# A change to a kernel

A Trainium2 kernel in raw Bass. Each change is traced through the code before it is run; then its result is given, and at the end why.

## The inputs

The reference program's inputs, by name, type and shape:

~~~text
x: float32 [16, 64, 512]
ctx_4096: float32 [16, 64, 512]
pos_BxS2: int32 [16, 64]
mask_BxSxS2_ik0: int32 [16, 64, 64]
L0_attn_mask: int32 [512, 512]
L0_attn_weight: float32 [512, 512]
L0_attn_bias: float32 [512]
L0_xattn_Wq: float32 [512, 4096]
L0_xattn_Wk: float32 [512, 1024]
L0_xattn_Wv: float32 [512, 1024]
L0_xattn_Wo: float32 [4096, 512]
L0_ffn_A: float32 [4, 16, 512]
L0_ffn_B: float32 [4, 512, 16]
L0_ffn_Wr: float32 [4, 512]
~~~

## The kernel

This version passes the check below. Parts that the changes do not touch are left out, as marked.

~~~python
from contextlib import ExitStack
import numpy as np
import concourse.bass as bass
from concourse import mybir
F32 = mybir.dt.float32
F32R = mybir.dt.float32r
I32 = mybir.dt.int32
ALU = mybir.AluOpType
ACT = mybir.ActivationFunctionType
AX = mybir.AxisListType
P = 128
HALF = P // 2
BLK = 32
# ... lines 14 to 19 left out
EXPERTS, RANK = 4, 16
ER = EXPERTS * RANK
# ... lines 22 to 29 left out
C_END = C_TRIL + EXPERTS * EXPERTS
C_ALL = C_END + MAX_POS // P * P
def shape_constants():
# ... lines 33 to 42 left out
    c[:, C_TRIL:C_END] = np.tril(np.ones((EXPERTS, EXPERTS), np.float32), -1).reshape(1, -1)
    return c
def decoder_layer(nc, x, ctx_in, pos, smask, w_mask, w_attn, bias, wq, wk, wv, wo, lora_a, lora_b, w_router,
                  consts, out):
    B, S, E = x.shape
    TOK = B * S
    TILES = TOK // P
    CH = E // P
    UTOK = BANK
    UTILES = UTOK // P
    UB = UTOK // S
    PAIRS = KV_HEADS // 2
    PW = 2 * HEAD_DIM
    HW = GROUP * HEAD_DIM
    UNITS = TOK // UTOK
    ROWS = BANK // BLK
    assert (B, S, E, UNITS, CH, GROUP) == (16, 64, 512, 2, 4, 4)
    SCORE_SCALE = 1.0 / float(np.sqrt(HEAD_DIM))
    x_rows = x.rearrange("b s e -> (b s) e")
    ctx_rows = ctx_in.rearrange("b s e -> (b s) e")
    out_rows = out.rearrange("b s e -> (b s) e")
    pos_row = pos.rearrange("b s -> (b s)")
    k_dram = nc.dram_tensor("k_scratch", (KV_HEADS, P, TOK), F32, kind="Internal").ap()
    v_dram = nc.dram_tensor("v_scratch", (KV_HEADS, P, TILES, HEAD_DIM), F32, kind="Internal").ap()
    with ExitStack() as stack:
        def sb(name, shape, dt=F32):
            return stack.enter_context(nc.sbuf_tensor(name, shape, dt))
        def sem(name):
            return stack.enter_context(nc.semaphore(name))
        bank = [stack.enter_context(nc.psum_tensor(f"bank{i}", [P, BANK], F32)) for i in range(8)]
        QK, SC, TR, WO = bank[0:2], bank[2:4], bank[4:6], bank[6:8]
# ... lines 74 to 80 stand in the diff
        FFN_GT = RING[0:2]
        FFN_Y = [RING[2], RING[3], SC[0], SC[1], RING[0], TR[0], TR[1], RING[2]]
        with ExitStack() as shared:
            k_rot, late_f32 = (shared.enter_context(nc.sbuf_tensor(n, shape, F32)) for n, shape in (
                ("k_rot", [P, KV_HEADS, TOK]), ("late_f32", [P, 10 * BANK])))
        k_split = sb("k_split", [P, KV_HEADS, TOK], F32R)
        late = sb("late", [P, 10 * BANK], F32R)
        con = sb("con", [P, C_END])
        ident = con[:, C_IDENT:C_BLOCKS]
        xnT_hi = sb("xnT_hi", [P, CH, TOK], F32R)
        xnT_lo = sb("xnT_lo", [P, CH, TOK], F32R)
        xacc = sb("xacc", [P, TILES, E])
        cosT = sb("cosT", [P, TOK])
        sinT = sb("sinT", [P, TOK])
        cap = sb("cap", [P, B // 2, 2, BLK])
        wide_hi = sb("wide_hi", [P, CH, TOK], F32R)
        wide_lo = sb("wide_lo", [P, CH, TOK], F32R)
        ctxT_hi, ctxT_lo = wide_hi, wide_lo
        wq_hi, wo_hi = wide_hi[:, :, 0:HW], wide_hi[:, :, HW:2 * HW]
        wq_lo, wo_lo = wide_lo[:, :, 0:HW], wide_lo[:, :, HW:2 * HW]
        mid_hi = sb("mid_hi", [P, GROUP * UTOK], F32R)
        mid_lo = sb("mid_lo", [P, GROUP * UTOK], F32R)
        half = CH * PW
        wk_hi, wk_lo = (m[:, 0:half].rearrange("p (c n) -> p c n", c=CH) for m in (mid_hi, mid_lo))
        wv_hi, wv_lo = (m[:, half:2 * half].rearrange("p (c n) -> p c n", c=CH) for m in (mid_hi, mid_lo))
        oT_hi, oT_lo = (m[:, :].rearrange("p (h t) -> p h t", h=GROUP) for m in (mid_hi, mid_lo))
        raw = sb("raw", [P, TILES, E])
# ... lines 108 to 121 stand in the diff
        y_scaled, ffn_xT = ffn[:, 0:UTILES, :], ffn[:, UTILES:2 * UTILES, :]
        gated = k_rot[:, 6, 0:UTILES * ER].rearrange("p (i n) -> p i n", i=UTILES)
        rope_tmp = sb("rope_tmp", [P, 4, UTOK])
        swapped, cos_part = rope_tmp[:, 0:2, :], rope_tmp[:, 2:4, :]
        pos_f = rope_tmp[:, 0:2, :].rearrange("p a b -> p (a b)")
        pos_i = rope_tmp[:, 2:4, :].rearrange("p a b -> p (a b)").bitcast(I32)
        gm_split = xnT_hi[:, 0, 0:UTOK]
        onehot = [m[:, :, UTOK:TOK] for m in (xnT_hi, xnT_lo)]
        turned = sb("turned", [P, 2, BANK])
        pT = sb("pT", [P, 2, BANK])
        v_now = sb("v_now", [P, TILES, HEAD_DIM])
        wT_hi, wT_lo = (late[:, n * CH * E:(n + 1) * CH * E].rearrange("p (c n) -> p c n", c=CH) for n in range(2))
        table = cap[:, :, :, :].rearrange("p b i k -> p (b i k)")
        xn1T_hi, xn1T_lo = late[:, 8 * BANK:9 * BANK], late[:, 9 * BANK:10 * BANK]
        table_hi, table_lo = xn1T_hi, xn1T_lo
        b_twice, b_low_twice = late[:, 0:E], late[:, E:2 * E]
        def pair(m):
# ... lines 139 to 155 left out
        X4_F32, X5_F32 = pair(k_rot[:, 4, :]), pair(k_rot[:, 3, :])
        B12_F32 = pair(k_rot[:, 5, :])
# ... lines 158 to 160 left out
        FIRST_SUM = {n: pair(k_rot[:, n, BANK:2 * BANK]) for n in (5, 6, 7)}
        arT = sb("arT", [P, CH, ER + EXPERTS])
# ... lines 163 to 168 left out
        block_sum = sb("block_sum", [P, CH, E // SPARSE_BLOCK])
        block_on = sb("block_on", [P, CH, E // SPARSE_BLOCK])
        half_max, other_max, row_max, half_sum, other_sum, row_sum, row_inv = (
            sb(n, [P, 2, ROWS]) for n in ("half_max", "other_max", "row_max", "half_sum", "other_sum", "row_sum", "row_inv"))
        logit = sb("logit", [P, UTILES, EXPERTS])
        cmp_gt = sb("cmp_gt", [P, UTILES, EXPERTS, EXPERTS])
        cmp_eq = sb("cmp_eq", [P, UTILES, EXPERTS, EXPERTS])
        g_rank = sb("g_rank", [P, UTILES, EXPERTS])
        g_exp = sb("g_exp", [P, UTILES, EXPERTS])
        g_sel = sb("g_sel", [P, UTILES, EXPERTS])
# ... lines 179 to 181 left out
        g_scale = sb("g_scale", [P, TILES])
        f_var = sb("f_var", [P, TILES])
        f_rstd = sb("f_rstd", [P, TILES])
        a_stats = sb("a_stats", [ER + EXPERTS, 6])
        a_mean = sb("a_mean", [ER + EXPERTS, 2])
        d_ident, d_con, d_pos, d_mask, d_w, d_bias, d_cap, d_small = (sem(n) for n in (
            "d_ident", "d_con", "d_pos", "d_mask", "d_w", "d_bias", "d_cap", "d_small"))
        d_ctx = [sem(f"d_ctx{i}") for i in range(TILES)]
        d_x = [sem(f"d_x{i}") for i in range(TILES)]
# ... lines 191 to 200 left out
        qk_filled, qk_act, qk_dve = sem("qk_filled"), sem("qk_act"), sem("qk_dve")
        block_filled, block_copied = sem("block_filled"), sem("block_copied")
        v_filled, v_copied = sem("v_filled"), sem("v_copied")
        tr_filled, tr_act, tr_dve = sem("tr_filled"), sem("tr_act"), sem("tr_dve")
# ... lines 205 to 211 left out
        small_turned, small_copied = sem("small_turned"), sem("small_copied")
        b_hi_done, b_split = sem("b_hi_done"), sem("b_split")
# ... lines 214 to 216 left out
        biased = sem("biased")
        rope_sin, rotated = sem("rope_sin"), sem("rotated")
        s_turned, capped, maxed, max_moved, max_full, shift_done = (sem(n) for n in (
            "s_turned", "capped", "maxed", "max_moved", "max_full", "shift_done"))
        exp_done, summed, sum_moved, sum_full, inverted, probs_ready = (sem(n) for n in (
            "exp_done", "summed", "sum_moved", "sum_full", "inverted", "probs_ready"))
        f_mg, f_logit, f_max, f_cmp, f_centred, f_exp, f_rank, f_chosen, f_sum, f_inv, f_scale, f_gated, f_gT, f_gT_hi, f_gT_lo, f_y, f_out, f_scaled, f_added, a_step = (
            sem(n) for n in ("f_mg", "f_logit", "f_max", "f_cmp", "f_centred", "f_exp", "f_rank", "f_chosen",
                             "f_sum", "f_inv", "f_scale", "f_gated", "f_gT", "f_gT_hi", "f_gT_lo", "f_y", "f_out", "f_scaled", "f_added", "a_step"))
        TR_W = TILES
        TR_SETUP = TR_W + CH
        TR_STAGE1 = TR_SETUP + 4 * PAIRS
        QK_K = UNITS
        QK_Q = QK_K + KV_HEADS * UNITS
        ADDED_1 = TILES
# ... lines 232 to 236 left out
        def v_bank(v):
            return SC[v % 2][:, :].rearrange("p (t g d) -> p t g d", t=2, g=2)
        def late_v_stage(v):
            return raw[:, TILES - 4 + v, :]
# ... lines 241 to 244 left out
        def q_bank(u, t, h):
            if isinstance(u, int) and u == 1:
                return (*QK, *SC)[h]
# ... lines 248 to 277 left out
        def o_bank(t, r, par):
            return TR[par] if r else ring(t, par)
# ... lines 280 to 286 left out
        def row_half(par):
            return slice(par * HALF, (par + 1) * HALF)
        block = stack.enter_context(nc.Block())
        @block.sync
        def _(sp):
            def load_ctx(n):
                sp.dma_start(raw[:, n, :], ctx_rows[n * P:(n + 1) * P, :]).then_inc(d_ctx[n], 16)
# ... lines 294 to 299 left out
            def load_wo(g, part):
                heads = slice(2 * part, 2 * part + 2)
# ... lines 302 to 304 left out
            for n in range(TILES):
# ... lines 306 to 330 left out
            sp.dma_start(bias_bc, bias.unsqueeze(0).broadcast_to([P, E])).then_inc(d_bias, 16)
# ... lines 332 to 337 left out
            for n in range(4, TILES):
# ... lines 339 to 342 left out
                for i in range(2):
                    sp.dma_start(cap[quad * BLK:(quad + 1) * BLK, :, i, :].bitcast(I32),
                                 mask_blocks[quad // 2, quad % 2, i]).then_inc(d_cap, 16)
            store_v(1, 0)
            store_v(1, 1)
            def keep_k(p, done):
                sp.wait_ge(rotated, QK_K + 4 * p + 4)
                sp.dma_start(k_dram[bass.ds(2 * p, 2)].rearrange("g p k -> p g k"),
                             k_rot[:, bass.ds(2 * p, 2), :]).then_inc(done, 16)
            keep_k(0, d_kept[0])
            with sp.Fori(1, PAIRS - 1) as p:
                next_wv(p)
                store_v(p, 2)
                next_wk(p)
                store_v(p, 3)
                store_v(p + 1, 0)
                store_v(p + 1, 1)
# ... lines 360 to 371 stand in the diff
                sp.dma_start(v_dram[2 * p:2 * p + 2, :, 2 * v:2 * v + 2, :].rearrange("g p t d -> p g (t d)"),
                             late_v_stage(v).rearrange("p (g n) -> p g n", g=2)).then_inc(d_stored[v % 2], 16)
            def load_v(g, first=False):
                if not first:
                    sp.wait_ge(o_filled, 4 * g)
                sp.dma_start(v_now[:, :, :], v_dram[bass.ds(g, 1)].rearrange("o k t d -> (o k) t d")).then_inc(d_v, 16)
            for n in range(2):
                sp.wait_ge(d_stored[n], 32 * PAIRS - 16)
            load_v(0, True)
            sp.wait_ge(tr_filled, TR_STAGE1)
            load_wo(0, 0)
            keep_k(PAIRS - 1, d_kept[1])
            def move_k(g):
                sp.wait_ge(scores_ready, 4 * g)
                sp.dma_start(k_now, k_dram[bass.ds(g, 1)].rearrange("o p k -> (o p) k")).then_inc(d_k, 16)
            def stage2(g, last=False):
                if not last:
                    wait_ready(sp, 3, g + 1)
                    load_wq(g + 2)
                move_k(g + 1)
                sp.wait_ge(wo_split, GROUP * (g + 1))
                load_wo(g + 1, 0)
                load_wo(g + 1, 1)
                load_v(g + 1)
            sp.wait_ge(wq_split, CH)
            load_wq(1)
            store_late_v(2)
            store_late_v(3)
            for n in range(2):
                sp.wait_ge(d_stored[n], 32 * PAIRS)
# ... lines 402 to 407 stand in the diff
            sp.wait_ge(wo_split, GROUP)
            load_wo(1, 0)
            load_wo(1, 1)
            load_v(1)
            sp.wait_ge(wq_split, 3 * CH)
            load_wq(3)
            move_k(2)
            sp.wait_ge(wo_split, GROUP * 2)
            load_wo(2, 0)
            load_wo(2, 1)
            load_v(2)
            with sp.Fori(2, KV_HEADS - 2) as g:
                stage2(g)
            stage2(KV_HEADS - 2, last=True)
            for n in range(TILES):
                sp.wait_ge(f_added if n < UTILES else f_out, n % UTILES + 1)
                sp.dma_start(out_rows[n * P:(n + 1) * P, :], xacc[:, n, :]).then_inc(d_out, 16)
            sp.wait_ge(d_out, 16 * TILES)
        @block.tensor
        def _(pe):
# ... lines 428 to 431 left out
            def transpose_tile(dst, rows, n=CH):
                for c in range(n):
                    t = pe.transpose(dst[:, c * P:(c + 1) * P], rows[:, c * P:(c + 1) * P], ident)
                return t
            def project_v(p, v, tiles=(0, 1), first=False):
                if 0 in tiles and (not isinstance(p, int) or 4 * p + v >= 2):
                    pe.wait_ge(v_copied, 4 * p + v - 1)
                for j in tiles:
                    tile = 2 * v + j
                    tok = slice(tile * P, (tile + 1) * P)
                    for c in range(CH):
                        if first and j == 0:
                            pe.wait_ge(wv0_split, c + 1)
                        m = mm3(SC[v % 2][:, j * PW:(j + 1) * PW], (ctxT_hi[:, c, tok], ctxT_lo[:, c, tok]),
# ... lines 446 to 449 left out
            def transpose_ctx(n):
                pe.wait_ge(d_ctx[n], 16)
                if n >= 6:
                    pe.wait_ge(tr_dve, n - 5)
                transpose_tile(CTX_T[n], raw[:, n, :]).then_inc(tr_filled, 1)
# ... lines 455 to 461 left out
            for n in range(TILES):
                transpose_ctx(n)
            pe.wait_ge(tr_dve, TILES)
            project_v(0, 0, first=True)
            project_v(0, 1)
            project_v(0, 2)
            pe.wait_ge(table_split, 1)
            rope_table(0)
            rope_table(1)
            pe.wait_ge(blocks_reduced, 1)
            pe.matmul(WO[0][:, 0:CH * (E // SPARSE_BLOCK)], con[:, C_BLOCKS:C_IOTA],
                      block_sum[:, :, :].rearrange("p c b -> p (c b)"), start=True, stop=True).then_inc(block_filled, 1)
            def transpose_w(c):
                pe.wait_ge(w_masked, 1)
                for r in range(CH):
                    m = pe.transpose(W_T[c][:, r * P:(r + 1) * P], w_rows[:, r, c * P:(c + 1) * P], ident)
                m.then_inc(tr_filled, 1)
# ... lines 479 to 485 stand in the diff
                m.then_inc(small_turned, 1)
                for c in range(CH):
                    m = pe.transpose(SMALL_T[1][0:ER, c * P:(c + 1) * P], b_rows[:, c, :], ident)
                m.then_inc(small_turned, 1)
            def project_k_tile(p, h, t, by_head=False):
                n, b = (2 * t + h, h) if by_head else (2 * h + t, t)
                pe.wait_ge(qk_dve, QK_K + 4 * p + n - 1)
                tok = slice(t * UTOK, (t + 1) * UTOK)
                col = slice(h * HEAD_DIM, (h + 1) * HEAD_DIM)
                for c in range(CH):
                    m = mm3(QK[b][:, :], (wk_hi[:, c, col], wk_lo[:, c, col]),
                            (ctxT_hi[:, c, tok], ctxT_lo[:, c, tok]), c == 0, c == CH - 1)
                m.then_inc(qk_filled, 1)
            def project_k(p, h):
                for t in range(UNITS):
                    project_k_tile(p, h, t)
            def project_k0(n):
                project_k_tile(0, n // 2, n % 2)
            def transpose_norm(p, second):
                for j in range(2):
                    k = 4 * p + 2 * second + j
                    pe.wait_ge(ln_out, 2 * (norm2_index(p) if second else norm1_index(p)) + j + 1)
                    pe.wait_ge(tr_dve, TR_W + j + 1 if isinstance(k, int) and k < 2 else TR_SETUP + k - 1)
                    transpose_tile(TR[j], (norm2 if second else norm1)[:, j, :]).then_inc(tr_filled, 1)
            def linear(p, j):
                pe.wait_ge(tr_dve, TR_SETUP + 4 * p + j + 1)
                hi, lo = xn1T_hi, xn1T_lo
                for c in range(CH):
                    cols = slice(c * P, (c + 1) * P)
# ... lines 515 to 555 left out
            def late_v(v):
                pe.wait_ge(shift_done, v - 1)
                for j in range(2):
                    tok = slice((2 * v + j) * P, (2 * v + j + 1) * P)
                    for c in range(CH):
                        m = mm3(TR[v % 2][:, j * PW:(j + 1) * PW], (ctxT_hi[:, c, tok], ctxT_lo[:, c, tok]),
                                (wv_hi[:, c, :], wv_lo[:, c, :]), c == 0, c == CH - 1)
                m.then_inc(v_filled, 1)
            def project_q(u, t, h, new_wq=None):
                tok = slice(t * UTOK, (t + 1) * UTOK)
                col = slice(h * HEAD_DIM, (h + 1) * HEAD_DIM)
# ... lines 567 to 579 left out
            def second_q(h):
                if h < 2:
                    pe.wait_ge(qk_dve, QK_Q + h + 1)
                else:
                    pe.wait_ge(s_turned, h - 1)
                project_q(1, 1, h)
            def scores(u, t):
                if not isinstance(u, int) or u > 0:
                    pe.wait_ge(s_turned, 2 * u)
                pe.wait_ge(rotated, QK_Q + GROUP * u + GROUP)
                for bp in range(UB // 2):
                    for par in range(2):
                        batch = 2 * bp + par
                        m = pe.matmul(SC[bp // 2][row_half(par), (bp % 2) * 256:(bp % 2 + 1) * 256],
# ... lines 594 to 597 left out
            def times_v(g, u, t, tiles_out=2):
# ... lines 599 to 601 left out
                for r in range(2):
# ... lines 603 to 605 left out
                    for i in range(2):
                        for par in range(2):
                            cols = slice(i * 256, (i + 1) * 256)
                            m = pe.matmul(o_bank(t, r, par)[:, cols], v_now[row_half(par), t * UTILES + 2 * r + i, :],
                                          pT[row_half(par), r, cols], start=True, stop=True)
                    m.then_inc(o_filled, 1)
            def project_out(u, i, dst):
                w_hi, w_lo = (wq_hi, wq_lo) if isinstance(u, int) and u >= LAST - 1 else (wo_hi, wo_lo)
                pe.wait_ge(o_lo, 4 * u + 2 * (i // 2) + 2)
                tok = slice(i * P, (i + 1) * P)
                for h in range(GROUP):
                    m = mm3(dst[:, :], (oT_hi[:, h, tok], oT_lo[:, h, tok]),
                            (w_hi[:, h, :], w_lo[:, h, :]), h == 0, h == GROUP - 1)
                m.then_inc(wo_filled, 1)
            def output_tile(g, u, t, i):
                pe.wait_ge(wo_split, GROUP * (g + 1))
                if not isinstance(u, int) or u < LAST - 1:
                    pe.wait_ge(qk_dve, QK_Q + GROUP * (u + 2) + i + 1)
                project_out(u, i, ring(1 - t, i))
            def unit(u, t, g_out, new_wq=None, first=False):
                scores(u, t)
# ... lines 627 to 632 stand in the diff
                if h < 2:
                    pe.wait_ge(qk_dve, QK_Q - 1 + h)
                else:
                    pe.wait_ge(x_added, ADDED_1 - 3 + h)
# ... lines 637 to 643 stand in the diff
                second_q(h)
            late_v(2)
            late_v(3)
            def multiply(i, j, dst, first=True, last=True):
                (w_hi, w_lo), (x_hi, x_lo) = W_OF[i], X_OF[i]
                col = slice(j * P, (j + 1) * P)
                for c in range(2):
                    m = mm3(dst[:, :], (w_hi[:, c, col], w_lo[:, c, col]), (x_hi[:, c, :], x_lo[:, c, :]),
                            first and c == 0, last and c == 1, goes_on=not (first and last))
                m.then_inc(FILLED[i][0], 1)
            def weights_of(i, g):
                wait_ready(pe, i, g)
                if i in X_PLACE:
                    pe.wait_ge(x_ready, X_PLACE[i])
            def m2(u, g):
                weights_of(2, g)
                for j in range(2):
                    pe.wait_ge(s_turned, 2 * u + j + 1)
                    multiply(2, j, SC[j])
# ... lines 663 to 687 left out
            def even_unit(g, last=False):
# ... lines 689 to 702 left out
                    pe.wait_ge(t1_added, t1_count(5, g + 1, j))
                    multiply(3, j, RING[j], first=False)
                if not last:
                    m2(u, g + 2)
                if last:
                    for i in range(UTILES):
                        if i >= 2:
                            pe.wait_ge(s_turned, 2 * u + i - 1)
                        project_out(u - 1, i, (*RING[2:4], *SC)[i])
                    return
                pe.wait_ge(t1_added, t1_count(3, g + 1, 0))
                project_out(u - 1, 0, RING[0])
                for j in range(2):
                    pe.wait_ge(c11_added, fast_count(g + 2, j))
                    project_out(u - 1, 1 + j, SC[j])
                pe.wait_ge(t1_added, t1_count(3, g + 1, 1))
                project_out(u - 1, 3, RING[1])
# ... lines 720 to 725 stand in the diff
            times_v(1, 3, 1)
            for h in range(GROUP):
                next_q(4, 0, h)
            output_tile(1, 3, 1, 0)
            output_tile(1, 3, 1, 1)
            weights_of(1, FIRST_FAST)
            for j in range(2):
                pe.wait_ge(qk_dve, QK_Q + GROUP * 5 + 3 + j)
                multiply(1, j, RING[2 + j], last=False)
            m2(4, FIRST_FAST)
            for i in range(2, UTILES):
                pe.wait_ge(x_added, ADDED_1 + UTILES * 3 + i - 1)
                project_out(3, i, RING[i - 2])
            with pe.Fori(2, KV_HEADS - 2) as g:
                odd_unit(g)
                pe.wait_ge(d_k, 16 * (g + 1))
                even_unit(g)
# ... lines 743 to 745 left out
            def ffn_transpose(*tiles):
                for n in tiles:
                    if n < 2:
                        pe.wait_ge(s_turned, 2 * LAST + 2)
# ... lines 750 to 753 left out
            def ffn_down(*tiles):
                for n in tiles:
# ... lines 756 to 759 left out
                    for c in range(CH):
                        m = pe.matmul(FFN_MG[n // UTILES][:, j * P:j * P + ER + EXPERTS],
                                      ffn_xT[:, j, c * P:(c + 1) * P], arT[:, c, :], start=(c == 0), stop=(c == CH - 1))
                    m.then_inc(f_mg, 1)
            def ffn_turn(t):
                pe.wait_ge(f_gated, t + 1)
                pe.wait_ge(x_added, ADDED_1 + UTILES * LAST + t + 1)
                for j in range(UTILES):
                    m = pe.transpose(FFN_GT[t][0:ER, j * P:(j + 1) * P], gated[:, j, :], ident)
                m.then_inc(f_gT, 1)
            def ffn_up(*tiles):
                for n in tiles:
                    pe.wait_ge(b_split, 2)
# ... lines 773 to 775 left out
                    if n == TILES - 1:
                        pe.wait_ge(f_scaled, 1)
                    j = n % UTILES
                    cols = slice(j * P, (j + 1) * P)
                    pe.matmul(FFN_Y[n][:, :], gm_split[:, cols], b_twice, start=True, stop=False)
                    pe.matmul(FFN_Y[n][:, :], gm_split[:, cols], b_low_twice, start=False, stop=True).then_inc(f_y, 1)
# ... lines 782 to 808 left out
        def _(act):
# ... lines 810 to 831 left out
            def cosines(t):
                act.wait_ge(qk_filled, t + 1)
                tok = slice(t * UTOK, (t + 1) * UTOK)
                copy(cosT[0:HALF, tok], QK[t][0:HALF, :])
                copy(cosT[HALF:P, tok], QK[t][0:HALF, :]).then_inc(qk_act, 1)
            for n in range(TILES):
# ... lines 838 to 851 left out
            copy(block_on[:, :, :].rearrange("p c b -> p (c b)"), WO[0][:, 0:CH * (E // SPARSE_BLOCK)]).then_inc(block_copied, 1)
# ... lines 853 to 856 left out
            def small_weights():
                act.wait_ge(small_turned, 1)
                copy(arT[:, :, :], bank_chunks(SMALL_T[0])[:, :, 0:ER + EXPERTS]).then_inc(small_copied, 1)
                act.wait_ge(small_turned, 2)
                copy(b_twice[0:ER, :], SMALL_T[1][0:ER, :])
                copy(b_twice[ER:P, :], SMALL_T[1][0:ER, :]).then_inc(b_hi_done, 1)
            def first_norm_hi(p, j):
                act.wait_ge(tr_filled, TR_SETUP + 4 * p + j + 1)
                if j:
                    act.wait_ge(wo_filled, 2 * p + 1)
                copy(xn1T_hi, TR[j][:, :]).then_inc(tr_act, 1)
# ... lines 868 to 871 left out
            def second_norm_hi(p):
                for j in range(2):
                    act.wait_ge(tr_filled, TR_SETUP + 4 * p + 2 + j + 1)
                    copy(tok_tile(xnT_hi, 2 * p + j), bank_chunks(TR[j])).then_inc(tr_act, 1)
# ... lines 876 to 878 left out
            def late_copy_v(v):
                act.wait_ge(v_filled, 4 * (PAIRS - 1) + v + 1)
                copy(late_v_stage(v).rearrange("p (g t d) -> p t g d", t=2, g=2),
                     TR[v % 2][:, :].rearrange("p (t g d) -> p t g d", t=2, g=2)).then_inc(v_copied, 1)
# ... lines 883 to 922 left out
            def round_wo(g):
                act.wait_ge(wo_filled, TILES * (g + 1))
# ... lines 925 to 930 left out
            def shift_halves(dst, src, j):
                part = slice(0, 2) if j is None else slice(j, j + 1)
# ... lines 933 to 945 left out
                    act.activation(turned[:, j, :], turned[:, j, :], ACT.Exp, scale=SCORE_SCALE).then_inc(exp_done, 1)
            def output_hi(u, t):
                for r in range(2):
                    act.wait_ge(o_filled, 2 * u + r + 1)
                    for par in range(2):
                        copy(o_view(oT_hi, r, par), o_rows(o_bank(t, r, par))).then_inc(o_hi, 1)
            def unit(u, t):
                swap_q(u + 1, 1 - t, 0)
                move_max(u)
                swap_q(u + 1, 1 - t, 1)
                exponentials(u)
                if u == 4:
                    round_weight(7, FIRST_FAST)
                    round_weight(6, FIRST_FAST)
                move_sum(u)
                swap_q(u + 1, 1 - t, 2)
                if u == 4:
# ... lines 963 to 968 stand in the diff
            swap_q(0, 0, 0)
            swap_q(0, 0, 1)
# ... lines 971 to 977 stand in the diff
            move_max(0, 1)
            exponentials(0, 0)
            swap_q(1, 1, 2)
            exponentials(0, 1)
            move_sum(0, 0)
            swap_q(1, 1, 3)
            move_sum(0, 1)
            late_copy_v(2)
            late_copy_v(3)
            def round_weight(i, g):
                if i in (1, 2, 4):
                    act.wait_ge(d_wq, 16 * g + 16)
                else:
                    wait_summed(act, i, g)
                if not is_first(g):
                    wait_filled(act, i, g - 1, 1)
                elif i in (1, 2, 4, 5):
# ... lines 995 to 1023 left out
            def round_wo_head(g, h):
                if h == 0:
                    act.wait_ge(wo_filled, TILES * (g + 1))
# ... lines 1027 to 1107 left out
            def ffn_gT_hi(t):
# ... lines 1109 to 1111 left out
                copy(gm_split[0:ER, :], FFN_GT[t][0:ER, :]).then_inc(f_gT_hi, 1)
# ... lines 1113 to 1134 left out
        def _(dve):
# ... lines 1136 to 1143 left out
            def lo_part(dst_lo, value, hi):
                return tt(dst_lo, value, hi.bitcast(F32), ALU.subtract)
            def carry_wait():
                dve.memset(tick[:, :], 0.0)
            def layernorm_stats(n, m, rows):
                carry_wait()
                for j in range(m):
                    dve.bn_stats(stats[:, j, :], rows(j)).then_inc(ln_stats, 1)
                dve.wait_ge(ln_stats, n + m)
                carry_wait()
                for j in range(m):
                    dve.bn_aggr(mean_var[:, j, :], stats[:, j, :]).then_inc(ln_aggr, 1)
# ... lines 1156 to 1158 left out
            def layernorm_apply(n, m, rows, dst):
                for j in range(m):
                    dve.wait_ge(ln_rstd, n + j + 1)
                    dve.tensor_scalar(dst(j), rows(j), mean_var[:, j, 0:1], rstd[:, j, :],
                                      ALU.subtract, ALU.mult).then_inc(ln_out, 1)
            def layernorm_pair(pair, rows, dst):
                layernorm_stats(2 * pair, 2, rows)
                layernorm_apply(2 * pair, 2, rows, dst)
# ... lines 1167 to 1174 left out
            def ctx_lo(n):
                dve.wait_ge(tr_act, n + 1)
                lo_part(tok_tile(ctxT_lo, n), bank_chunks(CTX_T[n]), tok_tile(ctxT_hi, n)).then_inc(tr_dve, 1)
            dve.memset(minus_half[:, :], -0.5).then_inc(const_set, 1)
            for n in range(TILES):
                ctx_lo(n)
            for c in range(CH):
                dve.wait_ge(wv0_hi_done, c + 1)
                lo_part(wv_lo[:, c, :], wv_raw[:, c, :], wv_hi[:, c, :]).then_inc(wv0_split, 1)
# ... lines 1184 to 1199 left out
            lo_part(table_lo, table, table_hi).then_inc(table_split, 1)
# ... lines 1201 to 1203 left out
            def sines(t):
                dve.wait_ge(qk_act, t + 1)
                tok = slice(t * UTOK, (t + 1) * UTOK)
# ... lines 1207 to 1215 left out
            def weight_lo(c):
                dve.wait_ge(tr_act, TR_W + c + 1)
                lo_part(wT_lo[:, c, :], W_T[c][:, :], wT_hi[:, c, :]).then_inc(tr_dve, 1)
            def rope(use, src, dst, t):
                b = use_parity(use)
                n = use[0] + use[1] - QK_K
                tok = slice(t * UTOK, (t + 1) * UTOK)
# ... lines 1223 to 1228 left out
            def rope_k(p, h, t, by_head=False):
                n, b = (2 * t + h, h) if by_head else (2 * h + t, t)
                dst = k_rot[:, bass.ds(2 * p + h, 1), t * UTOK:(t + 1) * UTOK].rearrange("p o k -> p (o k)")
                rope((QK_K + 4 * p, n), QK[b], by_batch(dst), t)
            def first_norm_lo(p, j):
                dve.wait_ge(tr_act, TR_SETUP + 4 * p + j + 1)
                lo_part(xn1T_lo, TR[j][:, :], xn1T_hi).then_inc(tr_dve, 1)
            def second_norm_lo(p):
                for j in range(2):
                    dve.wait_ge(tr_act, TR_SETUP + 4 * p + 2 + j + 1)
                    lo_part(tok_tile(xnT_lo, 2 * p + j), bank_chunks(TR[j]), tok_tile(xnT_hi, 2 * p + j)).then_inc(tr_dve, 1)
            def add_linear(p, j):
                rows = x_rows_of(p)(j)
                dve.wait_ge(biased, 2 * p + j + 1)
                dve.wait_ge(wo_filled, 2 * p + j + 1)
                tt(rows, rows, WO[j][:, :], ALU.add).then_inc(x_added, 1)
# ... lines 1245 to 1262 left out
            dve.wait_ge(tr_filled, TR_SETUP + 2)
# ... lines 1264 to 1270 left out
            for n in range(4, TILES):
                dve.wait_ge(d_x[n], 16)
            with dve.Fori(1, PAIRS - 1) as p:
                first_norm_lo(p, 0)
                dve.wait_ge(tr_filled, TR_SETUP + 4 * p + 2)
# ... lines 1276 to 1279 left out
                second_norm_stats(p)
                rope_k(p, 0, 0)
                second_norm_apply(p)
                rope_k(p, 0, 1)
                rope_k(p, 1, 0)
                second_norm_lo(p)
                rope_k(p, 1, 1)
            first_norm_lo(PAIRS - 1, 0)
            dve.wait_ge(d_cap, 16 * 2 * (P // BLK))
            dve.tensor_scalar(cap[:, :, :, :], cap[:, :, :, :].bitcast(I32), 0.0, NO_CAP, ALU.not_equal, ALU.mult).then_inc(cap_step, 1)
            dve.wait_ge(cap_step, 1)
            dve.tensor_scalar(cap[:, :, :, :], cap[:, :, :, :], MASK_FILL, None, ALU.add).then_inc(cap_step, 1)
            rope_k(PAIRS - 1, 0, 0, by_head=True)
            rope_k(PAIRS - 1, 1, 0, by_head=True)
            first_norm_lo(PAIRS - 1, 1)
            add_linear(PAIRS - 1, 0)
            rope_k(PAIRS - 1, 0, 1, by_head=True)
            rope_k(PAIRS - 1, 1, 1, by_head=True)
# ... lines 1298 to 1309 stand in the diff
                return a.unsqueeze(2).broadcast_to([P, ROWS, BLK])
            def turn_scores(u, j):
                if not isinstance(u, int) or u > 0:
# ... lines 1313 to 1320 stand in the diff
                dve.wait_ge(s_turned, 2 * u + j + 1)
                n = t * UTILES + 2 * j
                a = TR[j][:, :].rearrange("p (n h k) -> p n h k", n=2, h=GROUP)
                tt(a, a, cap[:, n:n + 2, :, :].rearrange("p n i k -> p n (i k)").unsqueeze(2)
                   .broadcast_to([P, 2, GROUP, S]), ALU.min).then_inc(capped, 1)
            def find_max(u, j):
                dve.wait_ge(capped, 2 * u + j + 1)
                dve.tensor_reduce(half_max[:, j, :], by_block(TR[j][:, :]), AX.X, ALU.max).then_inc(maxed, 1)
            def join_max(u, j=None):
                part, done, n = (slice(0, 2), 2, 2) if j is None else (slice(j, j + 1), j + 1, 1)
                dve.wait_ge(maxed, 2 * u + done)
                dve.wait_ge(max_moved, 2 * u + done)
                tt(row_max[:, part, :], half_max[:, part, :], other_max[:, part, :], ALU.max).then_inc(max_full, n)
            def shift(u, j):
                dve.wait_ge(max_full, 2 * u + j + 1)
                tt(by_block(turned[:, j, :]), by_block(TR[j][:, :]), spread(row_max[:, j, :]),
                   ALU.subtract).then_inc(shift_done, 1)
# ... lines 1338 to 1340 left out
            def join_sum(u, j=None):
                part, done, n = (slice(0, 2), 2, 2) if j is None else (slice(j, j + 1), j + 1, 1)
# ... lines 1343 to 1354 left out
            def output_lo(u, t, *halves):
                for r in halves or range(2):
                    for par in range(2):
                        dve.wait_ge(o_hi, 4 * u + 2 * r + par + 1)
                        lo_part(o_view(oT_lo, r, par), o_rows(o_bank(t, r, par)), o_view(oT_hi, r, par)).then_inc(o_lo, 1)
# ... lines 1360 to 1372 left out
            def add_output(u, t, i, src):
                dve.wait_ge(wo_filled, TILES + UTILES * u + i + 1)
                rows = xacc[:, t * UTILES + i, :]
                tt(rows, rows, src[:, :], ALU.add).then_inc(x_added, 1)
# ... lines 1377 to 1403 left out
            def add_c11(g, j):
                add_kept(2, g, j, SC[j], q_rot[0][:, :, j, :], (m1_kept, fast_count(g, j)), c11_added)
# ... lines 1406 to 1448 left out
            def even_unit(g, last=False):
# ... lines 1450 to 1480 left out
                if last:
                    turn_probs(u, 0)
                    turn_probs(u, 1)
                    for i in range(UTILES):
                        add_output(u - 1, 1, i, (*RING[2:4], *SC)[i])
                    return
                add_output(u - 1, 1, 0, RING[0])
                add_output(u - 1, 1, 1, SC[0])
                add_output(u - 1, 1, 2, SC[1])
# ... lines 1490 to 1492 left out
            def unit(u, t):
# ... lines 1494 to 1498 left out
                for j in range(2):
                    find_max(u, j)
                q_cos(u + 1, 1 - t, 0)
                join_max(u)
                shift(u, 0)
                shift(u, 1)
                q_cos(u + 1, 1 - t, 1)
                find_sum(u, 0)
                find_sum(u, 1)
                q_add(u + 1, 0)
                q_cos(u + 1, 1 - t, 2)
                join_sum(u)
                q_add(u + 1, 1)
                q_add(u + 1, 2)
                q_cos(u + 1, 1 - t, 3)
                add_output(u - 1, 1 - t, 0, ring(t, 0))
                q_add(u + 1, 3)
# ... lines 1516 to 1521 stand in the diff
                last_two = RING[0:2] if u == 4 else (ring(t, 2), ring(t, 3))
                add_output(u - 1, 1 - t, 2, last_two[0])
                add_output(u - 1, 1 - t, 3, last_two[1])
            for n in range(2):
                dve.wait_ge(d_stored[n], 32 * PAIRS - 16)
            dve.wait_ge(cap_step, 2)
            for h in range(GROUP):
                if h == 2:
# ... lines 1530 to 1538 stand in the diff
            unit(3, 1)
            unit(4, 0)
            with dve.Fori(2, KV_HEADS - 2) as g:
                odd_unit(g)
                even_unit(g)
            odd_unit(KV_HEADS - 2)
            even_unit(KV_HEADS - 2, last=True)
            def ffn_stats(*tiles):
                done = 4 * PAIRS + tiles[-1] + 1
                carry_wait()
                for j, n in enumerate(tiles):
                    dve.bn_stats(stats[:, j, :], xacc[:, n, :]).then_inc(ln_stats, 1)
                dve.wait_ge(ln_stats, done)
                carry_wait()
                for j in range(len(tiles)):
                    dve.bn_aggr(mean_var[:, j, :], stats[:, j, :]).then_inc(ln_aggr, 1)
                dve.wait_ge(ln_aggr, done)
                for j, n in enumerate(tiles):
                    dve.tensor_scalar(f_var[:, n:n + 1], mean_var[:, j, 1:2], EPS, None, ALU.add).then_inc(ln_var, 1)
            def ffn_gates(t):
                inner = FFN_MG[t][:, :].rearrange("p (i n) -> p i n", i=UTILES)
                def grid(a, axis):
                    return a.unsqueeze(axis).broadcast_to([P, UTILES, EXPERTS, EXPERTS])
# ... lines 1562 to 1566 left out
                tt(logits, inner[:, :, ER:ER + EXPERTS], rstds.unsqueeze(2).broadcast_to([P, UTILES, EXPERTS]),
# ... lines 1568 to 1572 left out
                tt(centred, logits, g_max[:, :].unsqueeze(2).broadcast_to([P, UTILES, EXPERTS]),
                   ALU.subtract).then_inc(f_centred, 1)
                tt(above, grid(logits, 2), grid(logits, 3), ALU.is_gt)
                dve.wait_ge(f_cmp, 3 * t + 1)
                tt(equal, equal, con[:, C_TRIL:C_END].rearrange("p (e f) -> p e f", e=EXPERTS).unsqueeze(1)
                   .broadcast_to([P, UTILES, EXPERTS, EXPERTS]), ALU.mult).then_inc(f_cmp, 1)
# ... lines 1579 to 1589 left out
                tt(gated.rearrange("p i (e r) -> p i e r", e=EXPERTS),
                   inner[:, :, 0:ER].rearrange("p i (e r) -> p i e r", e=EXPERTS),
                   chosen.unsqueeze(3).broadcast_to([P, UTILES, EXPERTS, RANK]), ALU.mult).then_inc(f_gated, 1)
# ... lines 1593 to 1598 left out
            def ffn_gT_lo(t):
                dve.wait_ge(f_gT_hi, t + 1)
                for i in range(2):
                    cols = slice(i * 2 * P, (i + 1) * 2 * P)
                    lo_part(gm_split[ER:P, cols], FFN_GT[t][0:ER, cols], gm_split[0:ER, cols]).then_inc(f_gT_lo, 1)
# ... lines 1604 to 1649 left out
            for n in range(UTILES, TILES):
                ffn_result(n)
        @block.gpsimd
        def _(pool):
            def lo_part(dst_lo, value, hi):
                return pool.tensor_tensor(dst_lo, value, hi.bitcast(F32), ALU.subtract)
# ... lines 1656 to 1661 left out
            def split_wk(p):
                pool.wait_ge(wk_hi_done, p + 1)
                lo_part(wk_lo, wk_raw, wk_hi).then_inc(wk_split, 1)
            def add_bias(p):
                for j in range(2):
                    pool.wait_ge(ln_out, 2 * norm1_index(p) + j + 1)
                    rows = xacc[:, bass.ds(2 * p + j, 1), :].rearrange("p o e -> p (o e)")
                    pool.tensor_tensor(rows, rows, bias_bc, ALU.add).then_inc(biased, 1)
            def split_wv(p):
                pool.wait_ge(wv_hi_done, p)
                lo_part(wv_lo, wv_raw, wv_hi).then_inc(wv_split, 1)
# ... lines 1673 to 1677 left out
            pool.tensor_tensor(w_blocks, w_blocks, block_sum[:, :, :].rearrange("p c b -> p (c b)").unsqueeze(2)
                               .broadcast_to([P, CH * (E // SPARSE_BLOCK), SPARSE_BLOCK]), ALU.mult).then_inc(w_masked, 1)
# ... lines 1680 to 1693 left out
            def split_wq(g):
                for c in range(CH):
                    pool.wait_ge(wq_hi_done, CH * g + c + 1)
                    lo_part(wq_lo[:, c, :], wq_raw[:, c, :], wq_hi[:, c, :]).then_inc(wq_split, 1)
            def split_wo(g):
                for h in range(GROUP):
                    pool.wait_ge(wo_hi_done, GROUP * g + h + 1)
                    lo_part(wo_lo[:, h, :], wo_raw[:, h, :], wo_hi[:, h, :]).then_inc(wo_split, 1)
# ... lines 1702 to 1706 left out
            def normalise(u, j):
                pool.wait_ge(inverted, 2 * u + j + 1)
                rows = turned[:, j, :].rearrange("p (n k) -> p n k", k=BLK)
                pool.tensor_tensor(rows, rows, row_inv[:, j, :].unsqueeze(2).broadcast_to([P, ROWS, BLK]),
# ... lines 1711 to 1716 left out
            def sum_first_weights():
# ... lines 1718 to 1721 left out
                pool.tensor_tensor(s3, A11_RAW, A21_RAW, ALU.subtract).then_inc(w_summed, 1)
                sum_w(5, g, A21_RAW, A22_RAW, ALU.add)
                wait_summed(pool, 7, g)
                pool.tensor_tensor(s2, A22_RAW, s3, ALU.subtract).then_inc(w_summed, 1)
                wait_summed(pool, 6, g)
                pool.tensor_tensor(s4, A12_RAW, s2, ALU.subtract).then_inc(w_summed, 1)
# ... lines 1728 to 1730 left out
            def split_x(i, value):
                pool.wait_ge(x_rounded, X_PLACE[i])
                lo_part(X_OF[i][1], value, X_OF[i][0]).then_inc(x_ready, 1)
            def sum_weights(g):
                wait_ready(pool, 4, g)
                sum_w(7, g, A11_RAW, A21_RAW, ALU.subtract)
                sum_w(5, g, A21_RAW, A22_RAW, ALU.add)
                wait_summed(pool, 5, g)
                sum_w(6, g, A22_RAW, A11_RAW, ALU.subtract)
                wait_summed(pool, 6, g)
                sum_w(3, g, A12_RAW, A22_RAW, ALU.subtract)
            def split_weight(i, g):
                wait_rounded(pool, i, g)
                lo_part(W_OF[i][1], weight_sum(i, g), W_OF[i][0]).then_inc(w_ready, 1)
# ... lines 1745 to 1788 left out
            pool.wait_ge(tr_dve, TR_SETUP + 4 * PAIRS)
            pool.wait_ge(wo_filled, TILES)
# ... lines 1791 to 1796 left out
            pool.tensor_tensor(X7_F32, X7_F32, B12_F32, ALU.subtract).then_inc(x_summed, 1)
# ... lines 1798 to 1805 left out
            sum_x(3, X5_F32, B12_F32, B11_F32, ALU.subtract)
# ... lines 1807 to 1809 left out
            sum_x(4, X4_F32, B21_F32, X6_F32, ALU.subtract)
# ... lines 1811 to 1837 left out
            for h in range(GROUP):
                pool.wait_ge(wo_hi_done, GROUP * (KV_HEADS - 1) + h + 1)
                lo_part(wq_lo[:, h, :], wo_raw[:, h, :], wq_hi[:, h, :]).then_inc(wo_split, 1)
            for n in range(TILES):
# ... lines 1842 to 1863 left out
~~~

## The check

Each version is built for the chip and then run in the instruction-level simulator with its race detector on. The run must end, and the outputs must be finite and agree with the reference within bounds. A version can fail by a data race, a semaphore race, a deadlock, NaN or inf, wrong values, a read of memory that it has not written, or a refusal by the build. The simulator fills memory that was never written with NaN and refuses most reads of bytes that still belong to an earlier tile.

## Change 1, to the kernel above

~~~diff
--- before.py
+++ after.py
@@ -74,7 +74,8 @@
         RING = [*WO, *QK]
         CTX_T = [*TR, *QK, *WO, *TR]
         W_T = [*TR, *WO]
-        SMALL_T = TR
+        SMALL_T = SC
+        SMALL_UNIT = 2
         LAST_OUT = RING
         FFN_X = SC
         FFN_MG = TR
@@ -108,14 +109,14 @@
         wq_raw, wo_raw = raw[:, 0:CH, :], raw[:, CH:2 * CH, :]
         norm1, norm2 = raw[:, 0:2, :], raw[:, CH:CH + 2, :]
         bias_bc = raw[:, CH + 2, :]
-        b_rows = raw[:, CH + 2, 0:CH * ER].rearrange("p (c r) -> p c r", c=CH)
-        ar_rows = raw[0:ER + EXPERTS, CH + 3, :]
         q_mem = sb("q_mem", [P, GROUP * UTOK])
         wk_raw = q_mem[:, 0:CH * PW].rearrange("p (c n) -> p c n", c=CH)
         wv_raw = q_mem[:, CH * PW:2 * CH * PW].rearrange("p (c n) -> p c n", c=CH)
         w_rows = k_rot[:, 4:6, :].rearrange("p a (b n) -> p (a b) n", n=E)
         m_rows = k_rot[:, 6:8, :].rearrange("p a (b n) -> p (a b) n", n=E)
         k_now = k_rot[:, 0, :]
+        b_rows = k_rot[:, 6, 0:CH * ER].rearrange("p (c r) -> p c r", c=CH)
+        ar_rows = k_rot[0:ER + EXPERTS, 7, 0:E]
         q_rot = (q_mem[:, :].rearrange("p (b h q) -> p b h q", b=UB, h=GROUP),
                  k_rot[:, 1:3, :].rearrange("p a (b h q) -> p (a b) h q", h=GROUP, q=S))
         ffn = k_rot[:, 1:5, :].rearrange("p a (b n) -> p (a b) n", n=E)
@@ -360,12 +361,6 @@
                 keep_k(p, d_kept[0])
             sp.wait_ge(tr_filled, TR_SETUP + 4 * (PAIRS - 1) + 2)
             load_wq(0)
-            sp.wait_ge(biased, TILES)
-            sp.dma_start(ar_rows[0:ER, :], lora_a.rearrange("e r k -> (e r) k")).then_inc(d_small, 16)
-            sp.dma_start(ar_rows[ER:ER + EXPERTS, :], w_router).then_inc(d_small, 16)
-            for c in range(CH):
-                sp.dma_start(b_rows[:, c, :].rearrange("p (e r) -> p e r", e=EXPERTS),
-                             lora_b[:, c * P:(c + 1) * P, :].rearrange("e p r -> p e r")).then_inc(d_small, 16)
             def store_late_v(v):
                 p = PAIRS - 1
                 sp.wait_ge(v_copied, 4 * p + v + 1)
@@ -402,6 +397,11 @@
             load_wo(0, 1)
             for n in range(2):
                 sp.wait_ge(d_kept[n], (48, 16)[n])
+            sp.dma_start(ar_rows[0:ER, :], lora_a.rearrange("e r k -> (e r) k")).then_inc(d_small, 16)
+            sp.dma_start(ar_rows[ER:ER + EXPERTS, :], w_router).then_inc(d_small, 16)
+            for c in range(CH):
+                sp.dma_start(b_rows[:, c, :].rearrange("p (e r) -> p e r", e=EXPERTS),
+                             lora_b[:, c * P:(c + 1) * P, :].rearrange("e p r -> p e r")).then_inc(d_small, 16)
             move_k(1)
             sp.wait_ge(wq_split, 2 * CH)
             load_wq(2)
@@ -479,7 +479,7 @@
             def transpose_small():
                 pe.wait_ge(a_step, 3)
                 pe.wait_ge(d_small, 16 * (2 + CH))
-                pe.wait_ge(tr_dve, TR_SETUP + 4 * PAIRS)
+                pe.wait_ge(s_turned, 2 * SMALL_UNIT + 2)
                 for c in range(CH):
                     m = pe.transpose(SMALL_T[0][:, c * P:c * P + ER + EXPERTS], ar_rows[:, c * P:(c + 1) * P],
                                      con[0:ER + EXPERTS, 0:ER + EXPERTS])
@@ -627,6 +627,8 @@
                 times_v(g_out, u - 1, 1 - t, tiles_out=0 if first else 2)
                 for h in range(GROUP):
                     next_q(u, t, h, new_wq)
+                if u == SMALL_UNIT:
+                    transpose_small()
                 for i in range(UTILES):
                     output_tile(g_out, u - 1, 1 - t, i)
             for h in range(GROUP):
@@ -637,7 +639,7 @@
                 if h == 2:
                     transpose_norm(PAIRS - 1, 1)
                 project_q(0, 0, h, new_wq=0)
-            transpose_small()
+            pe.wait_ge(tr_dve, TR_SETUP + 4 * PAIRS)
             second_q(0)
             scores(0, 0)
             for h in range(1, GROUP):
@@ -720,6 +722,8 @@
             unit(1, 1, 0, new_wq=CH, first=True)
             pe.wait_ge(d_k, 16)
             unit(2, 0, 0)
+            pe.wait_ge(small_copied, 1)
+            pe.wait_ge(b_split, 2)
             unit(3, 1, 1, new_wq=2 * CH)
             pe.wait_ge(d_k, 32)
             scores(4, 0)
@@ -963,6 +967,8 @@
                     round_weight(1, FIRST_FAST)
                     round_weight(2, FIRST_FAST)
                 swap_q(u + 1, 1 - t, 3)
+                if u == SMALL_UNIT:
+                    small_weights()
             round_wq(0)
             swap_halves((QK_K + 4 * (PAIRS - 1), 2), QK[0])
             swap_halves((QK_K + 4 * (PAIRS - 1), 3), QK[1])
@@ -971,7 +977,6 @@
             second_norm_hi(PAIRS - 1)
             swap_q(0, 0, 2)
             swap_q(0, 0, 3)
-            small_weights()
             swap_q(1, 1, 0)
             move_max(0, 0)
             swap_q(1, 1, 1)
@@ -1298,12 +1303,13 @@
             add_linear(PAIRS - 1, 1)
             second_norm_stats(PAIRS - 1)
             second_norm_apply(PAIRS - 1)
-            dve.wait_ge(d_small, 16 * (2 + CH))
-            dve.bn_stats(a_stats[:, :], ar_rows).then_inc(a_step, 1)
-            dve.wait_ge(a_step, 1)
-            dve.bn_aggr(a_mean[:, :], a_stats[:, :]).then_inc(a_step, 1)
-            dve.wait_ge(a_step, 2)
-            dve.tensor_scalar(ar_rows, ar_rows, a_mean[:, 0:1], None, ALU.subtract).then_inc(a_step, 1)
+            def centre_small():
+                dve.wait_ge(d_small, 16 * (2 + CH))
+                dve.bn_stats(a_stats[:, :], ar_rows).then_inc(a_step, 1)
+                dve.wait_ge(a_step, 1)
+                dve.bn_aggr(a_mean[:, :], a_stats[:, :]).then_inc(a_step, 1)
+                dve.wait_ge(a_step, 2)
+                dve.tensor_scalar(ar_rows, ar_rows, a_mean[:, 0:1], None, ALU.subtract).then_inc(a_step, 1)
             def by_block(a):
                 return a.rearrange("p (n k) -> p n k", k=BLK)
             def spread(a):
@@ -1313,8 +1319,6 @@
                     dve.wait_ge(o_lo, 4 * u)
                 else:
                     dve.wait_ge(tr_dve, TR_SETUP + 4 * PAIRS)
-                    dve.wait_ge(small_copied, 1)
-                    dve.wait_ge(b_split, 2)
                 dve.wait_ge(scores_ready, 2 * u + j + 1)
                 dve.transpose(TR[j][:, :], SC[j][:, :]).then_inc(s_turned, 1)
             def cap_scores(u, t, j):
@@ -1516,6 +1520,12 @@
                 add_output(u - 1, 1 - t, 1, ring(t, 1))
                 turn_probs(u, 0)
                 turn_probs(u, 1)
+                if u == SMALL_UNIT - 1:
+                    centre_small()
+                if u == SMALL_UNIT:
+                    dve.wait_ge(b_hi_done, 1)
+                    for rows in (slice(0, ER), slice(ER, P)):
+                        lo_part(b_low_twice[rows, :], SMALL_T[1][0:ER, :], b_twice[0:ER, :]).then_inc(b_split, 1)
                 if u == 4:
                     add_c11(FIRST_FAST, 0)
                     add_c11(FIRST_FAST, 1)
@@ -1530,9 +1540,6 @@
                     second_norm_lo(PAIRS - 1)
                 q_cos(0, 0, h)
                 q_add(0, h)
-            dve.wait_ge(b_hi_done, 1)
-            for rows in (slice(0, ER), slice(ER, P)):
-                lo_part(b_low_twice[rows, :], SMALL_T[1][0:ER, :], b_twice[0:ER, :]).then_inc(b_split, 1)
             first_unit()
             unit(1, 1)
             unit(2, 0)
~~~

### Trace

1. Hunks in order.
 - `SMALL_T` moves from `TR` to `SC`; `SMALL_UNIT = 2` is new.
 - `b_rows` moves from `raw[:, 6, 0:256]` to `k_rot[:, 6, 0:256]`. `ar_rows` moves from `raw[0:68, 7, :]` to `k_rot[0:68, 7, 0:512]`.
 - SP: the six `d_small` DMAs and `wait_ge(biased, TILES)` leave their place. The DMAs return after the `d_kept` waits, before `move_k(1)`.
 - PE: `transpose_small` waits `s_turned >= 6` instead of `tr_dve`, and is called in `unit(2)` after `next_q`. A `tr_dve` wait stands at its old place. `small_copied` and `b_split` waits precede `unit(3)`.
 - ACT: `small_weights` moves to the end of `unit(2)`.
 - DVE: the centring becomes `centre_small` in `unit(1)`. Two waits leave `turn_scores(0, j)`, and the `b_low_twice` writes move into `unit(2)`.

2. Who holds the new SBUF bytes? Planes 6 and 7 of `k_rot` receive K of heads 6 and 7 through `rope_k(3, ...)`. Their reader is `keep_k(3, d_kept[1])`, which moves `k_rot[:, bass.ds(6, 2), :]`. The new DMAs stand below `sp.wait_ge(d_kept[n], (48, 16)[n])`, so that read has landed. `d_kept[0] = 48` counts p = 0, 1, 2, and `d_kept[1] = 16` counts p = 3. The older tenant `m_rows` precedes the rotary writes. This side closes.

3. Who else uses planes 6 and 7 before unit 2's transposes?
 - `k_now` is plane 0, `q_rot[1]` is 1:3, `ffn` is 1:5, X5 is 3, X4 is 4 and B12 is 5.
 - `FIRST_SUM` takes columns 512:1024 of planes 5 to 7. `b_rows` ends at column 256 and `ar_rows` at 512, so neither meets it.
 - `gated` is plane 6 but belongs to the tail.
 - X6, X7, B11 and B21 are placed in lines left out. Pool writes X7 after `pool.wait_ge(wo_filled, TILES)`. `late_f32` is a candidate: beyond `b_twice` and `b_low_twice` it has 8 banks free, and that wait is what ends the PE reads of `wT`. The printed lines do not fix the place. This stays an open risk, not a finding.

4. Is the removed `biased` wait still needed? `bias_bc` lives in `raw[:, 6, :]`, and `late_copy_v(2)` overwrites that row. Formerly SP ordered the small DMAs behind `biased = 8`, and the chain ran on from there. Now: DVE `add_linear(3, 1)` waits `biased >= 2*3 + 1 + 1 = 8`. It precedes `shift` in DVE order; PE `late_v(2)` waits `shift_done >= 1`; ACT `late_copy_v(2)` waits `v_filled >= 15`. The Pool reads are therefore ordered before the overwrite. `load_wo(0, 0)` goes to rows 4 and 5 and does not touch the bias. Closed by `add_linear`.

5. Was the old small block also ordering `SC` or `TR` for unit 0?
 - `turn_scores(0, j)` writes TR. It keeps `dve.wait_ge(tr_dve, TR_SETUP + 4 * PAIRS)`, and the small tenants have gone from TR, so the two dropped waits have no TR contents to protect.
 - `scores(0, 0)` writes SC after V copies emptied it. PE waits `rotated >= QK_Q + 4`. DVE signals that only after `dve.wait_ge(d_stored[n], 32 * PAIRS - 16)`, and those stores wait for `v_copied`. That covers the earlier V stages. Closed.

6. Can `centre_small` obtain its data?
 - DVE in `unit(1)` waits `d_small >= 16 * 6 = 96`: two DMAs plus four, each 16.
 - SP must pass `wq_split >= 4`, the late stores and `d_kept` first. The late V comes from the first unit: PE computes `late_v(2)` and `late_v(3)` before `unit(1)`, and ACT copies them before its units. No SP wait ahead of the DMAs needs a unit 1 result in the printed lines.
 - `move_k(1)` waits `scores_ready >= 4` and follows them, so the new loads are not stuck behind it.
 - All 68 partitions of `ar_rows` are filled (0:64 and 64:68) before `bn_stats`. `a_step` runs 1, 2, 3 with a wait between dependent DVE instructions, as the Trainium skill (VectorE) requires of a same-engine read after write. Closed.

7. Does PE in `unit(2)` wait for something behind it? The order is `scores(2)`, `times_v(1)`, `next_q` four times, `transpose_small`, then output tiles. `a_step >= 3` comes from DVE unit 1. After `centre_small`, DVE needs only unit 0's output tiles, which PE issued in unit 1. `s_turned >= 6` comes from `turn_scores(2, 0)` and `(2, 1)`. Those wait `o_lo >= 8`, for which `times_v(1)` has already been issued. No cycle here.

8. Could the next Q projection share SC while scores or small transposes sit there? The explicit SC use is `if isinstance(u, int) and u == 1: return (*QK, *SC)[h]`, the second Q done before unit 1. The other returns of `q_bank` are left out. The output tiles use `ring(1 - t, i)`, whose banks are WO and QK. `times_v` uses TR and the ring. The transposes start only after both score banks were turned (count 6), so DVE's score reads of SC have completed.

9. ACT and DVE in unit 2.
 - ACT finishes the four swaps, exponentials and `move_sum(2)` before `small_weights`, so DVE's `turn_probs(2, j)` does not need ACT past that point.
 - PE raises `small_turned` to 1 and 2 without needing ACT. ACT then copies `arT` from SC[0] and `b_twice` from SC[1] and signals `b_hi_done`.
 - DVE has by then taken output tiles 0 and 1, which PE issues after the transposes; their `qk_dve` waits ask for `q_cos(3, 1, 0)` and `q_cos(3, 1, 1)`, earlier in DVE order. It waits `b_hi_done >= 1`, subtracts, and raises `b_split` to 2. No cycle.

10. Is there a PSUM bank conflict? ACT and DVE both read SC[1], but DVE starts only after `b_hi_done`, which rides on the second of ACT's two copies from it. PE's write of SC[1] ends before `small_turned = 2`. ACT reads SC[0] while PE writes SC[1], different banks. The Trainium skill (PSUM) makes bank and quadrant the unit to guard, and these waits do so.

11. Does unit 3 overwrite SC too soon? `pe.wait_ge(small_copied, 1)` and `pe.wait_ge(b_split, 2)` precede `unit(3, ...)`, whose `scores(3)` is the next printed SC writer. PE has issued all unit 2 output tiles, so DVE can reach the `b_split` increments. Nothing holds DVE or ACT for unit 3 before that.

12. Are `b_twice` and `b_low_twice` written too late or over live data? They are `late[:, 0:1024]`, once part of `wT_hi`, whose last PE reads precede `wo_filled = 8`, which DVE awaited in `add_linear`. PE's printed readers are in `ffn_up`, behind `b_split >= 2`. `arT` is read in `ffn_down`, after PE's `small_copied` wait. The subtract has one PSUM input and one SBUF input, with both inputs at partition 0. It is legal for VectorE.

13. Weighing: the dropped `biased` ordering is rebuilt through `add_linear`, and both wait loops in unit 2 unwind. The riskiest access is the small DMA into planes 6 and 7 of `k_rot`; the visible tenants close at the `d_kept` waits and the column split. The leftover danger is an unprinted Pool temporary in those planes, which would be a data race. On the printed lines, a pass is forecast.

Verdict before the run: it passes the check (chance of passing: 66 in 100).

### Result

The version passed the check. It also gave the right result on a Trainium2 chip.

## Why change 1 passed

A near version failed with a data race:

~~~text
RaceCondition: Single-core race (core 0)
READ(xnT_hi) without proper synchronization with prior op WRITE(xnT_hi) which is Activation instruction #98, but this READ is only synchronized with Activation instructions through #95.
Prior Instruction I-2892 : ACT Activation wait:S[tr_filled]>=27 out=[dt.float32r@xnT_hi_set+768:[[4096, 128], [1024, 4], [1, 128]]] in=[dt.float32@bank4_set:[[512, 128], [1, 512]], 0, 1, 0] func=ActivationFunctionType.Copy  update:S[tr_act]++1
[cut]
~~~

From that version to this one:

~~~diff
--- before.py
+++ after.py
@@ -640,4 +640,5 @@
                     transpose_norm(PAIRS - 1, 1)
                 project_q(0, 0, h, new_wq=0)
+            pe.wait_ge(tr_dve, TR_SETUP + 4 * PAIRS)
             second_q(0)
             scores(0, 0)
~~~

The place where the near version broke was the removal of `transpose_small()` from PE's path before `second_q(0)`. That call also carried PE's wait on `tr_dve` before the second Q projection. `second_q(0)` calls `project_q(1, 1, h)`, which takes token half 1, columns 512 to 1023, so it covers norm tiles 4 to 7. Tiles 6 and 7 are written by `second_norm_hi(PAIRS - 1)` and `second_norm_lo(PAIRS - 1)`.

Change 1 leaves `pe.wait_ge(tr_dve, TR_SETUP + 4 * PAIRS)` in its place: 12 + 16 = 28. DVE raises counts 27 and 28 only after `tr_act` 27 and 28, so both the hi and lo tiles are done.

The near version lacks only that line. Its message names ACT's write of `xnT_hi` at offset 768, tile 6, with `tr_filled` at 27 = 12 + 12 + 2 + 0 + 1. The unnamed reader is likely `second_q(0)`. Its other printed waits do not reach that far: `transpose_norm(3, 1)` asks `tr_dve` only for 25 and 26, and head 0's `qk_dve` wait appears to be met (the body of `q_cos` is left out) by Q work that DVE issues before `second_norm_lo` at `h == 2`. The deciding rule, that engines are ordered only through semaphores, comes from the Trainium skill's architecture page; the message shows the write and the buffer, and does not print the reading instruction.

The trace in hindsight. The forecast was right, but no step decided it by the real risk. Step 1 listed the kept `tr_dve` wait; step 5 asked what the old block ordered only for SC and TR, and never for `xnT_hi` and `xnT_lo`. Step 13 therefore named the small DMA as the riskiest access. Step 9's "`q_cos(3, 1, 0)` and `q_cos(3, 1, 1)`" as the source of `qk_dve` rests on left-out lines, as do step 4's rows for `load_wo` and step 8's `q_bank`. The run settles step 3's doubt for this version: no race arose in `k_rot` planes 6 and 7.

To carry over. When a block is moved later on an engine, list every wait it carried and check which later instructions on that engine relied on each, including reads of buffers the block itself never touched.
